# A change to a kernel

A Trainium2 kernel in Tile for eight cores. Each change is traced through the code before it is run; then its result is given, and at the end why.

## The inputs

From the reference program:

~~~python
kernel_name = 'mk_conv_attn_hybrid_d2_conv_nchw256_r2_97eb2b'
~~~

The reference program's inputs, by name, type and shape, before any split over the cores:

~~~text
x: bfloat16 [16, 128, 32, 32]
L0_conv_gamma: bfloat16 [128]
L0_conv_beta: bfloat16 [128]
L0_conv_run_mean: bfloat16 [128]
L0_conv_run_var: bfloat16 [128]
L0_conv_qkv_w: bfloat16 [384, 128]
L0_conv_qkv_b: bfloat16 [384]
L0_conv_out_w: bfloat16 [128, 128]
L0_conv_out_b: bfloat16 [128]
L1_attn_kln_weight: bfloat16 [8, 1, 16]
L1_attn_kln_bias: bfloat16 [8, 1, 16]
L1_attn_vln_weight: bfloat16 [8, 1, 16]
L1_attn_vln_bias: bfloat16 [8, 1, 16]
L1_ffn_gate_w: bfloat16 [128, 8]
L1_ffn_gate_b: bfloat16 [8]
L1_ffn_W1: bfloat16 [8, 128, 256]
L1_ffn_b1: bfloat16 [8, 256]
L1_ffn_W2: bfloat16 [8, 256, 128]
L1_ffn_b2: bfloat16 [8, 128]
~~~

## The kernel

This version passes the check below.

~~~python
import concourse.tile as tile
from concourse import mybir, bass
from concourse.masks import make_identity
from concourse.replica_groups import PhysicalAddress, get_dma_mask_from_physical, logical_to_physical_core_id
F32 = mybir.dt.float32
BF = mybir.dt.bfloat16
I32 = mybir.dt.int32
AF = mybir.ActivationFunctionType
ALU = mybir.AluOpType
AX = mybir.AxisListType
NB = 2
MANUAL = {mybir.EngineType.SP}
SCALE = 1.0 / (128.0 ** 0.5)
SAFE = 72.0
def input_shard_spec():
    return {"x": (("core_a", "core_b", "hbm"), None, None, None)}
def kernel(tc, ins, outs):
    nc = tc.nc
    x = ins["x"]
    out = outs[0]
    from contextlib import ExitStack
    with ExitStack() as ctx:
        cst = ctx.enter_context(tc.tile_pool(name="cst", bufs=1))
        big = ctx.enter_context(tc.tile_pool(name="big", bufs=2))
        wk = ctx.enter_context(tc.tile_pool(name="wk", bufs=2))
        ptp = ctx.enter_context(tc.tile_pool(name="ptp", bufs=5))
        pS = ctx.enter_context(tc.tile_pool(name="pS", bufs=2, space=bass.MemoryType.PSUM))
        pA = ctx.enter_context(tc.tile_pool(name="pA", bufs=1, space=bass.MemoryType.PSUM))
        snd = ctx.enter_context(tc.tile_pool(name="snd", bufs=1))
        dram = ctx.enter_context(tc.tile_pool(name="dram", bufs=2, space=bass.MemoryType.DRAM))
        pM = ctx.enter_context(tc.tile_pool(name="pM", bufs=2, space=bass.MemoryType.PSUM))
        if MANUAL:
            ctx.enter_context(tc.manual_schedule(engines=MANUAL))
        def mtile(dt, n):
            return pM.tile([128, n], dt, name="m", tag="m")
        bnp = cst.tile([128, 2], BF, name="bnp")
        Wn = cst.tile([128, 3, 128], BF, name="Wn")
        X = cst.tile([128, NB, 1024], BF, name="X")
        V1 = cst.tile([5, 128], BF, name="V1")
        V2 = cst.tile([19, 128], BF, name="V2")
        xv = x[:, :, :, :].rearrange("b c h w -> c b (h w)")
        def colap(name):
            return ins[name][:].rearrange("(c o) -> c o", o=1)
        def row(tl, r, name):
            nc.sync.dma_start(out=tl[r:r + 1, :], in_=ins[name][:].rearrange("(o c) -> o c", o=1))
        with nc.allow_non_contiguous_dma(reason="per-channel parameters"):
            nc.sync.dma_start(out=bnp[:, 0:1], in_=colap("L0_conv_run_var"))
            nc.scalar.dma_start(out=bnp[:, 1:2], in_=colap("L0_conv_gamma"))
        nc.sync.dma_start(out=Wn[:], in_=ins["L0_conv_qkv_w"][:, :].rearrange("(j p) c -> p j c", p=128))
        nc.scalar.dma_start(out=X[:, 0, 0:512], in_=xv[:, 0, 0:512])
        row(V1, 0, "L0_conv_run_mean")
        row(V1, 1, "L0_conv_beta")
        nc.sync.dma_start(
            out=V1[2:5, :].rearrange("t (h d) -> t h d", h=4),
            in_=ins["L0_conv_qkv_b"][:].rearrange("(h t d) -> t h d", h=4, t=3))
        nc.sync.dma_start(out=X[:, 0, 512:1024], in_=xv[:, 0, 512:1024])
        idb = cst.tile([128, 128], BF, name="idb")
        make_identity(nc, idb[:])
        ones = cst.tile([128, 128], BF, name="ones")
        epsc = cst.tile([128, 1], F32, name="epsc")
        nc.vector.memset(epsc[:], 1e-5)
        nc.vector.memset(ones[:], 1.0)
        QZ, EV = {}, {}
        for b in range(NB):
            QZ[b] = big.tile([128, 4, 1024], BF, name="QZ")
        nc.vector.memset(QZ[0][:].bitcast(F32), 0.0)
        row(V2, 0, "L0_conv_out_b")
        for nm, r in (("L1_attn_kln_weight", 1), ("L1_attn_kln_bias", 2)):
            nc.sync.dma_start(out=V2[r:r + 1, :], in_=ins[nm][:, :, :].rearrange("h o d -> o (h d)"))
        nc.sync.dma_start(out=V2[3:19, :], in_=ins["L1_ffn_b1"][:, :].rearrange("e (c p) -> (e c) p", p=128))
        nc.sync.dma_start(out=X[:, 1, :], in_=xv[:, 1, :])
        OWn = cst.tile([128, 128], BF, name="OWn")
        WVb = cst.tile([128, 128], BF, name="WVb")
        BVb = cst.tile([128, 128], BF, name="BVb")
        GW = cst.tile([128, 8], BF, name="GW")
        GBb = cst.tile([128, 8], BF, name="GBb")
        B2 = cst.tile([8, 128], BF, name="B2")
        W1 = cst.tile([128, 8, 256], BF, name="W1")
        W2 = cst.tile([128, 8, 2, 128], BF, name="W2")
        def late_loads():
            nc.sync.dma_start(out=OWn[:], in_=ins["L0_conv_out_w"][:, :])
            nc.sync.dma_start(out=WVb[:], in_=ins["L1_attn_vln_weight"][:, :, :].rearrange("h o d -> o (h d)").to_broadcast([128, 128]))
            nc.sync.dma_start(out=BVb[:], in_=ins["L1_attn_vln_bias"][:, :, :].rearrange("h o d -> o (h d)").to_broadcast([128, 128]))
            nc.sync.dma_start(out=GW[:], in_=ins["L1_ffn_gate_w"][:, :])
            nc.sync.dma_start(out=GBb[:], in_=ins["L1_ffn_gate_b"][:].rearrange("(o c) -> o c", o=1).to_broadcast([128, 8]))
            nc.sync.dma_start(out=B2[:], in_=ins["L1_ffn_b2"][:, :])
            nc.sync.dma_start(out=W1[:], in_=ins["L1_ffn_W1"][:, :, :].rearrange("e d h -> d e h"))
            nc.sync.dma_start(out=W2[:], in_=ins["L1_ffn_W2"][:, :, :].rearrange("e (c p) d -> p e c d", p=128))
        def rsqrt(y, v, shape, nm):
            sh = wk.tile(shape, I32, name=nm + "s")
            w = wk.tile(shape, F32, name=nm + "h")
            a = wk.tile(shape, F32, name=nm + "a")
            nc.vector.tensor_scalar(out=sh[:], in0=v.bitcast(I32), scalar1=1, scalar2=None, op0=ALU.logical_shift_right)
            nc.vector.tensor_scalar(out=y.bitcast(I32), in0=sh[:], scalar1=-1.0, scalar2=1597463007.0, op0=ALU.mult, op1=ALU.add)
            nc.vector.tensor_tensor(out=a[:], in0=y, in1=y, op=ALU.mult)
            nc.vector.tensor_tensor(out=w[:], in0=a[:], in1=v, op=ALU.mult)
            nc.vector.tensor_scalar(out=a[:], in0=w[:], scalar1=0.375526862, scalar2=-1.252149508, op0=ALU.mult, op1=ALU.add)
            nc.vector.tensor_tensor(out=a[:], in0=a[:], in1=w[:], op=ALU.mult)
            nc.vector.scalar_tensor_tensor(out=y, in0=a[:], scalar=1.876622830, in1=y, op0=ALU.add, op1=ALU.mult)
        sdv = cst.tile([128, 1], F32, name="sdv")
        warm = cst.tile([128, 1], F32, name="warm")
        nc.scalar.activation(warm[:], epsc[:], AF.Sqrt)
        nc.scalar.activation(sdv[:], bnp[:, 0:1], AF.Sqrt, bias=epsc[:, 0:1])
        nc.scalar.activation(warm[:], epsc[:], AF.Exp)
        nc.vector.reciprocal(out=sdv[:], in_=sdv[:])
        sg = cst.tile([128, 1], F32, name="sg")
        nc.vector.tensor_tensor(out=sg[:], in0=sdv[:], in1=bnp[:, 1:2], op=ALU.mult)
        wps = mtile(BF, 384)
        for j in range(3):
            nc.tensor.transpose(wps[:, j * 128:(j + 1) * 128], Wn[:, j, :], idb[:])
        wview = wps[:].rearrange("c (h t d) -> c t h d", h=4, t=3)
        WTs = cst.tile([128, 3, 128], BF, name="WTs")
        WTu = cst.tile([128, 3, 128], BF, name="WTu")
        for t in (1, 0):
            nc.vector.tensor_scalar(out=WTs[:, t, :].rearrange("c (h d) -> c h d", h=4), in0=wview[:, t], scalar1=sg[:, 0:1], scalar2=None, op0=ALU.mult)
        nc.vector.tensor_copy(out=WTu[:, 0, :].rearrange("c (h d) -> c h d", h=4), in_=wview[:, 0])
        bq = cst.tile([128, 3], F32, name="bq")
        cols = cst.tile([128, 5], F32, name="cols")
        cols2 = cst.tile([128, 19], F32, name="cols2")
        QT, KT, VA = {}, {}, {}
        def kmm(b, ck):
            p = mtile(F32, 512)
            nc.tensor.matmul(p[:], WTs[:, 1, :], X[:, b, ck * 512:(ck + 1) * 512], start=True, stop=True)
            return p
        def qkv_tiles(b):
            QT[b] = big.tile([128, 1024], BF, name="QT")
            KT[b] = big.tile([128, 1024], BF, name="KT")
            VA[b] = big.tile([128, 8, 4, 33], BF, name="VA")
            nc.gpsimd.memset(VA[b][:, :, :, 32:33], 1.0)
        def kev(b, ck, p):
            nc.vector.tensor_copy(out=KT[b][:, ck * 512:(ck + 1) * 512], in_=p[:])
        def qmm(b, ck):
            p = mtile(F32, 512)
            nc.tensor.matmul(p[:], WTs[:, 0, :], X[:, b, ck * 512:(ck + 1) * 512], start=True, stop=True)
            return p
        def qev(b, ck, p, act):
            c = slice(ck * 512, (ck + 1) * 512)
            if act:
                nc.scalar.activation(QT[b][:, c], p[:], AF.Identity, bias=bq[:, 0:1])
            else:
                nc.vector.tensor_scalar(out=QT[b][:, c], in0=p[:], scalar1=bq[:, 0:1], scalar2=None, op0=ALU.add)
            for h in range(4):
                nc.sync.dma_start(out=QZ[b][32 * h:32 * h + 32, h, c], in_=QT[b][32 * h:32 * h + 32, c])
        def vv_(b, g):
            p = mtile(F32, 512)
            for i in range(4):
                kt = g * 4 + i
                nc.tensor.matmul(p[:, i * 128:(i + 1) * 128], X[:, b, kt * 128:(kt + 1) * 128], WTs[:, 2, :], start=True, stop=True)
            nc.vector.tensor_copy(out=VA[b][:, g * 4:(g + 1) * 4, :, 0:32],
                                  in_=p[:].rearrange("p (k h d) -> p k h d", k=4, h=4))
        qkv_tiles(0)
        kp = kmm(0, 0)
        nc.scalar.activation(KT[0][:, 0:128], kp[:, 0:128], AF.Identity)
        vps = pA.tile([128, 8], BF, name="vps", tag="acc0")
        nc.tensor.transpose(vps[:, 0:5], V1[:], idb[0:5, 0:5])
        nc.vector.tensor_copy(out=cols[:], in_=vps[:, 0:5])
        tb0 = cst.tile([128, 1], F32, name="tb0")
        nc.vector.tensor_tensor(out=tb0[:], in0=sg[:], in1=cols[:, 0:1], op=ALU.mult)
        tb = cst.tile([128, 1], BF, name="tb")
        nc.vector.tensor_tensor(out=tb[:], in0=cols[:, 1:2], in1=tb0[:], op=ALU.subtract)
        bps = pA.tile([128, 4], F32, name="bps", tag="acc1")
        nc.tensor.matmul(bps[:, 0:1], WTu[:, 0, :], tb[:], start=True, stop=True)
        nc.vector.tensor_tensor(out=bq[:, 0:1], in0=bps[:, 0:1], in1=cols[:, 2:3], op=ALU.add)
        nc.scalar.activation(KT[0][:, 128:512], kp[:, 128:512], AF.Identity)
        for t, dst in ((2, WTs), (2, WTu)):
            if dst is WTs:
                nc.vector.tensor_scalar(out=dst[:, t, :].rearrange("c (h d) -> c h d", h=4), in0=wview[:, t], scalar1=sg[:, 0:1], scalar2=None, op0=ALU.mult)
            else:
                nc.vector.tensor_copy(out=dst[:, t, :].rearrange("c (h d) -> c h d", h=4), in_=wview[:, t])
        qp = qmm(0, 0)
        qev(0, 0, qp, True)
        late_loads()
        def qkv_rest0():
            vv_(0, 0)
            yield
            kp = kmm(0, 1)
            kev(0, 1, kp)
            yield
            vv_(0, 1)
            yield
            qp = qmm(0, 1)
            qev(0, 1, qp, False)
            yield
        def qkv1():
            qkv_tiles(1)
            for ck in range(2):
                kp = kmm(1, ck)
                yield
                kev(1, ck, kp)
                qp = qmm(1, ck)
                yield
                qev(1, ck, qp, False)
                vv_(1, ck)
                yield
        K = {}
        def consts():
            nc.gpsimd.memset(bm[:], 1.0)
            nc.gpsimd.affine_select(out=bm[:], in_=bm[:], compare_op=ALU.is_ge, fill=0.0, base=0,
                                    pattern=[[-16, 8], [0, 16]], channel_multiplier=1)
            nc.gpsimd.affine_select(out=bm[:], in_=bm[:], compare_op=ALU.is_ge, fill=0.0, base=15,
                                    pattern=[[16, 8], [0, 16]], channel_multiplier=-1)
            nc.gpsimd.memset(QZ[1][:], 0.0)
            for u in range(3):
                EV[u] = snd.tile([128, 8, 512 if u else 1024], BF, name=f"every{u}")
                nc.gpsimd.memset(EV[u][:], 0.0)
            yield
            nc.vector.tensor_scalar(out=Cm[:], in0=idb[:], scalar1=-1.0 / 128.0, scalar2=None, op0=ALU.add)
            nc.vector.scalar_tensor_tensor(out=RXd[:, 0:128], in0=bmf, scalar=-1.0 / 16.0, in1=idb[:], op0=ALU.mult, op1=ALU.add)
            for dd in D:
                nc.gpsimd.memset(dd[:, :, 136:144], 0.0)
            nc.vector.tensor_scalar(out=RXd[:, 128:136], in0=bm[:, :, 0], scalar1=0.25, scalar2=-1.0 / 32.0, op0=ALU.mult, op1=ALU.add)
            p = mtile(BF, 256)
            nc.tensor.transpose(p[:, 0:128], OWn[:], idb[:])
            nc.tensor.transpose(p[:, 128:147], V2[:], idb[0:19, 0:19])
            nc.vector.tensor_copy(out=RWt[:], in_=p[:, 0:128])
            nc.vector.tensor_copy(out=cols2[:], in_=p[:, 128:147])
            nc.vector.tensor_copy(out=esel[:], in_=idb[0:8, 0:3].unsqueeze(2).to_broadcast([8, 3, 128]))
            p = mtile(F32, 8)
            nc.tensor.matmul(p[:], Cm[:], GW[:], start=True, stop=True)
            nc.vector.tensor_copy(out=RXd[:, 136:144], in_=p[:])
            nc.vector.tensor_tensor(out=GL[:], in0=p[:], in1=RXd[:, 136:144], op=ALU.subtract)
            yield
            p = mtile(F32, 288)
            nc.tensor.matmul(p[:, 0:144], OWn[:], RXd[:], start=True, stop=True)
            nc.tensor.matmul(p[:, 144:272], OWn[:], Cm[:], start=True, stop=True)
            nc.tensor.matmul(p[:, 272:273], WTu[:, 2, :], tb[:], start=True, stop=True)
            nc.vector.tensor_copy(out=RWd[:], in_=p[:, 0:144])
            nc.vector.tensor_copy(out=RWc[:], in_=p[:, 144:272])
            bvc = cst.tile([128, 1], BF, name="bvc")
            nc.vector.tensor_tensor(out=bvc[:], in0=p[:, 272:273], in1=cols[:, 4:5], op=ALU.add)
            yield
            p = mtile(F32, 4)
            nc.tensor.matmul(p[:, 0:1], RWt[:], bvc[:], start=True, stop=True)
            obc = cst.tile([128, 1], F32, name="obc")
            nc.vector.tensor_tensor(out=obc[:], in0=p[:, 0:1], in1=cols2[:, 0:1], op=ALU.add)
            nc.vector.tensor_scalar(out=OBC[:], in0=ones[:], scalar1=obc[:, 0:1], scalar2=None, op0=ALU.mult)
            yield
            p = mtile(F32, 276)
            nc.tensor.matmul(p[:, 0:144], OBC[:], RXd[:], start=True, stop=True)
            nc.tensor.matmul(p[:, 144:272], OBC[:], idb[:], start=True, stop=True)
            nc.tensor.matmul(p[:, 272:273], Cm[:], OBC[:, 0:1], start=True, stop=True)
            nc.vector.tensor_copy(out=OBd[:], in_=p[:, 0:144])
            nc.vector.tensor_copy(out=OBt[:], in_=p[:, 144:272])
            nc.vector.tensor_copy(out=obm[:], in_=p[:, 272:273])
            yield
            kwc, kbc = cols2[:, 1:2], cols2[:, 2:3]
            t1 = wk.tile([128, 128], F32, name="a1")
            t2 = wk.tile([128, 128], F32, name="a2")
            nc.vector.scalar_tensor_tensor(out=t1[:], in0=WVb[:], scalar=1.0 / 1024.0, in1=bmf, op0=ALU.mult, op1=ALU.mult)
            nc.vector.scalar_tensor_tensor(out=t2[:], in0=BVb[:], scalar=1.0 / 1024.0, in1=bmf, op0=ALU.mult, op1=ALU.mult)
            nc.vector.tensor_scalar(out=kWV[:], in0=t1[:], scalar1=kwc, scalar2=None, op0=ALU.mult)
            nc.vector.tensor_scalar(out=bWV[:], in0=t1[:], scalar1=kbc, scalar2=None, op0=ALU.mult)
            nc.vector.tensor_scalar(out=kBV[:], in0=t2[:], scalar1=kwc, scalar2=None, op0=ALU.mult)
            nc.vector.tensor_scalar(out=t2[:], in0=t2[:], scalar1=kbc, scalar2=1024.0, op0=ALU.mult, op1=ALU.mult)
            nc.vector.tensor_tensor(out=C0[:], in0=t2[:], in1=idb[:], op=ALU.add)
            yield
        bm = cst.tile([128, 8, 16], F32, name="bm")
        bmf = bm[:].rearrange("p h d -> p (h d)")
        Cm = cst.tile([128, 128], BF, name="Cm")
        RXd = cst.tile([128, 144], BF, name="RXd")
        RWd = cst.tile([128, 144], BF, name="RWd")
        RWt = cst.tile([128, 128], BF, name="RWt")
        RWc = cst.tile([128, 128], BF, name="RWc")
        obm = cst.tile([128, 1], F32, name="obm")
        GX = RXd[:, 136:144]
        esel = cst.tile([8, 3, 128], BF, name="esel")
        GL = cst.tile([128, 8], BF, name="GL")
        D = [cst.tile([128, 4, 144], BF, name=f"d{g}") for g in range(2)]
        OBC = cst.tile([128, 128], BF, name="OBC")
        OBd = cst.tile([128, 144], F32, name="OBd")
        OBt = cst.tile([128, 128], F32, name="OBt")
        kWV = cst.tile([128, 128], F32, name="kWV")
        bWV = cst.tile([128, 128], F32, name="bWV")
        kBV = cst.tile([128, 128], F32, name="kBV")
        C0 = cst.tile([128, 128], F32, name="C0")
        AV = {}
        def attn(b):
            steps = [(qh, kt, p) for qh in range(2) for kt in range(8) for p in range(2)]
            St = {}
            def smm(i):
                qh, kt, p = steps[i]
                S = pS.tile([128, 2, 512], F32, name="S", tag="S")
                for j in range(2):
                    h = 2 * p + j
                    if (b == 0 and i < 8) or i % 4 == 3:
                        nc.tensor.matmul(S[:, j, :], KT[b][32 * h:32 * h + 32, kt * 128:(kt + 1) * 128],
                                         QT[b][32 * h:32 * h + 32, qh * 512:(qh + 1) * 512], start=True, stop=True)
                    else:
                        nc.tensor.matmul(S[:, j, :], KT[b][:, kt * 128:(kt + 1) * 128],
                                         QZ[b][:, h, qh * 512:(qh + 1) * 512], start=True, stop=True)
                St[i] = S
            smm(0)
            smm(1)
            acc = None
            for i, (qh, kt, p) in enumerate(steps):
                if kt == 0 and p == 0:
                    acc = [pA.tile([128, 4, 2, 33], F32, name=f"acc{q}", tag=f"acc{q}") for q in range(2)]
                PT = ptp.tile([128, 2, 512], BF, name="PT")
                nc.scalar.activation(PT[:], St.pop(i)[:], AF.Exp, scale=SCALE)
                if i + 2 < len(steps):
                    smm(i + 2)
                yield
                for j in range(2):
                    for qt in range(4):
                        nc.tensor.matmul(acc[p][:, qt, j, :], PT[:, j, qt * 128:(qt + 1) * 128], VA[b][:, kt, 2 * p + j, :],
                                         start=(kt == 0 and j == 0 and qt == 0), stop=(kt == 7), skip_group_check=True)
                if kt == 7:
                    if p == 0:
                        av = wk.tile([128, 4, 4, 32], BF, name="av")
                        AV[b, qh] = av
                    rc = wk.tile([128, 4, 2, 1], F32, name="rc")
                    nc.vector.reciprocal(out=rc[:], in_=acc[p][:, :, :, 32:33])
                    nc.vector.tensor_tensor(out=av[:, :, 2 * p:2 * p + 2, :], in0=acc[p][:, :, :, 0:32],
                                            in1=rc[:].to_broadcast([128, 4, 2, 32]), op=ALU.mult)
        hsel = cst.tile([128, 4], F32, name="hsel")
        Pm = (cst.tile([128, 2, 512], BF, name="Pm"), cst.tile([128, 8, 128], BF, name="PTm"))
        safe = cst.tile([128, 1], I32, name="safe")
        def guard():
            mx = cst.tile([128, 4], F32, name="mx")
            for b in range(NB):
                AVT[b] = big.tile([128, 1024], BF, name="AVT")
                nc.gpsimd.memset(AVT[b][:], 0.0)
                for n, t in ((0, QT[b]), (1, KT[b])):
                    nc.vector.tensor_reduce(out=mx[:, 2 * b + n:2 * b + n + 1], in_=t[:], axis=AX.X, op=ALU.max, apply_absolute_value=True)
                    yield
            nc.vector.tensor_reduce(out=hsel[:], in_=idb[:].rearrange("p (h d) -> p h d", h=4), axis=AX.X, op=ALU.add)
            pr = cst.tile([128, 2, 4], BF, name="pr")
            for b in range(NB):
                nc.vector.tensor_scalar(out=pr[:, b, :], in0=hsel[:], scalar1=mx[:, 2 * b:2 * b + 1], scalar2=mx[:, 2 * b + 1:2 * b + 2], op0=ALU.mult, op1=ALU.mult)
            p = mtile(F32, 8)
            nc.tensor.matmul(p[:], ones[:], pr[:].rearrange("p b h -> p (b h)"), start=True, stop=True)
            ok = cst.tile([128, 8], F32, name="ok")
            nc.vector.tensor_scalar(out=ok[:], in0=p[:], scalar1=SAFE / SCALE, scalar2=None, op0=ALU.is_le)
            nc.vector.tensor_reduce(out=safe[:], in_=ok[:], axis=AX.X, op=ALU.min)
            yield
            with tc.If(nc.values_load(safe[0:1, 0:1], min_val=0, max_val=1) < 1):
                for b in range(NB):
                    with tc.For_i(0, 8, 1) as i:
                        attn_max(b, i)
            yield
        def attn_max(b, i):
            q = bass.ds(i * 128, 128)
            av = wk.tile([128, 128], BF, name="avm")
            for h in range(4):
                S = [mtile(F32, 512) for j in range(2)]
                nm = wk.tile([128, 2], F32, name="nm")
                P, PT = Pm
                for j in range(2):
                    nc.tensor.matmul(S[j][:], QZ[b][:, h, q], KT[b][:, j * 512:(j + 1) * 512], start=True, stop=True)
                    nc.vector.tensor_reduce(out=nm[:, j:j + 1], in_=S[j][:], axis=AX.X, op=ALU.max)
                nc.vector.tensor_tensor(out=nm[:, 0:1], in0=nm[:, 0:1], in1=nm[:, 1:2], op=ALU.max)
                nc.vector.tensor_scalar(out=nm[:, 0:1], in0=nm[:, 0:1], scalar1=-SCALE, scalar2=None, op0=ALU.mult)
                for j in range(2):
                    nc.scalar.activation(P[:, j, :], S[j][:], AF.Exp, scale=SCALE, bias=nm[:, 0:1])
                for j in range(2):
                    tp = mtile(BF, 512)
                    for k in range(4):
                        nc.tensor.transpose(tp[:, k * 128:(k + 1) * 128], P[:, j, k * 128:(k + 1) * 128], idb[:])
                    nc.vector.tensor_copy(out=PT[:, 4 * j:4 * j + 4, :], in_=tp[:].rearrange("p (k c) -> p k c", k=4))
                acc = mtile(F32, 33)
                for kt in range(8):
                    nc.tensor.matmul(acc[:], PT[:, kt, :], VA[b][:, kt, h, :], start=(kt == 0), stop=(kt == 7))
                rc = wk.tile([128, 1], F32, name="rcm")
                nc.vector.reciprocal(out=rc[:], in_=acc[:, 32:33])
                nc.vector.tensor_scalar(out=av[:, 32 * h:32 * h + 32], in0=acc[:, 0:32], scalar1=rc[:, 0:1], scalar2=None, op0=ALU.mult)
            tp = mtile(BF, 128)
            nc.tensor.transpose(tp[:], av[:], idb[:])
            nc.vector.tensor_copy(out=AVT[b][:, q], in_=tp[:])
        AVT, NN, RR, TCT, LG, TG, T2 = {}, {}, {}, {}, {}, {}, {}
        T2B, U2T, CWT, CWB = {}, {}, {}, {}
        def p1(b, g):
            if g == 0:
                NN[b] = big.tile([128, 8, 132], BF, name="NN")
                RR[b] = big.tile([128, 8], F32, name="RR")
                TCT[b] = big.tile([128, 1024], BF, name="TCT")
                TG[b] = big.tile([128, 8, 8], F32, name="TG")
                T2[b] = big.tile([128, 8, 128], F32, name="T2")
                nc.gpsimd.memset(NN[b][:, :, 128:129], 1.0)
            av = AV[b, g]
            last = b == 1 and g == 1
            tp = mtile(BF, 512)
            for qt in range(4):
                nc.tensor.transpose(tp[:, qt * 128:(qt + 1) * 128], av[:, qt].rearrange("p h d -> p (h d)"), idb[:])
            nc.vector.copy_predicated(out=AVT[b][:, g * 512:(g + 1) * 512], mask=safe[:].to_broadcast([128, 512]), data=tp[:])
            yield
            d = D[g]
            sq = wk.tile([128, 4, 144], BF, name="sq")
            ss = wk.tile([128, 4, 9], F32, name="ss")
            for i2 in range(2):
                k = slice(i2 * 2, i2 * 2 + 2)
                p = mtile(F32, 288)
                for i in range(2):
                    tt = g * 4 + i2 * 2 + i
                    o = p[:, i * 144:(i + 1) * 144]
                    nc.tensor.matmul(o, X[:, b, tt * 128:(tt + 1) * 128], RXd[:], start=True, stop=False)
                    nc.tensor.matmul(o[:, 136:144], X[:, b, tt * 128:(tt + 1) * 128], GL[:], start=False, stop=False)
                    nc.tensor.matmul(o, AVT[b][:, tt * 128:(tt + 1) * 128], RWd[:], start=False, stop=True)
                pv = p[:].rearrange("p (k c) -> p k c", k=2)
                nc.vector.tensor_tensor(out=d[:, k, 0:136], in0=pv[:, :, 0:136],
                                        in1=OBd[:, 0:136].unsqueeze(1).to_broadcast([128, 2, 136]), op=ALU.add)
                nc.vector.tensor_tensor(out=TG[b][:, g * 4 + 2 * i2:g * 4 + 2 * i2 + 2, :], in0=pv[:, :, 136:144],
                                        in1=OBd[:, 136:144].unsqueeze(1).to_broadcast([128, 2, 8]), op=ALU.add)
                if last:
                    nc.scalar.activation(sq[:, k, :], d[:, k, :], AF.Square)
                else:
                    nc.gpsimd.tensor_tensor(out=sq[:, k, :], in0=d[:, k, :], in1=d[:, k, :], op=ALU.mult)
                yield
            for i2 in range(2):
                k = slice(i2 * 2, i2 * 2 + 2)
                nc.vector.tensor_reduce(out=ss[:, k, :], in_=sq[:, k, :].rearrange("p k (h d) -> p k h d", d=16), axis=AX.X, op=ALU.add)
            vv = wk.tile([128, 36], F32, name="vv")
            s1 = wk.tile([128, 4], F32, name="s1")
            yield
            nc.vector.tensor_reduce(out=s1[:], in_=ss[:], axis=AX.X, op=ALU.add)
            nc.vector.tensor_scalar(out=vv[:, 0:32].rearrange("p (k h) -> p k h", k=4), in0=ss[:, :, 0:8], scalar1=1.0 / 15.0, scalar2=None, op0=ALU.mult)
            nc.vector.tensor_scalar(out=vv[:, 32:36], in0=s1[:], scalar1=1.0 / 128.0, scalar2=1e-5, op0=ALU.mult, op1=ALU.add)
            yield
            rs = wk.tile([128, 36], F32, name="rs")
            rsqrt(rs[:], vv[:], [128, 36], "p1")
            nc.gpsimd.tensor_copy(out=RR[b][:, g * 4:(g + 1) * 4], in_=rs[:, 32:36])
            yield
            sd = wk.tile([128, 36], F32, name="sd")
            nc.vector.tensor_tensor(out=sd[:], in0=rs[:], in1=vv[:], op=ALU.mult)
            nc.vector.scalar_tensor_tensor(out=sd[:, 0:32].rearrange("p (k h) -> p k h", k=4),
                                           in0=sd[:, 32:36].unsqueeze(2).to_broadcast([128, 4, 8]), scalar=1e-5,
                                           in1=sd[:, 0:32].rearrange("p (k h) -> p k h", k=4), op0=ALU.mult, op1=ALU.add)
            nc.vector.reciprocal(out=sd[:, 0:32], in_=sd[:, 0:32])
            nc.vector.tensor_tensor(out=NN[b][:, g * 4:(g + 1) * 4, 0:128].rearrange("p k (h d) -> p k h d", d=16),
                                    in0=d[:, :, 0:128].rearrange("p k (h d) -> p k h d", d=16),
                                    in1=sd[:, 0:32].rearrange("p (k h) -> p k h", k=4).unsqueeze(3).to_broadcast([128, 4, 8, 16]), op=ALU.mult)
            yield
        def tok(b, g):
            c = slice(g * 512, (g + 1) * 512)
            p = mtile(F32, 512)
            nc.tensor.matmul(p[:], Cm[:], X[:, b, c], start=True, stop=False)
            nc.tensor.matmul(p[:], RWc[:], AVT[b][:, c], start=False, stop=True)
            last = b == 1 and g == 1
            if last:
                nc.scalar.activation(TCT[b][:, c], p[:], AF.Identity, bias=obm[:, 0:1])
            else:
                nc.vector.tensor_scalar(out=TCT[b][:, c], in0=p[:], scalar1=obm[:, 0:1], scalar2=None, op0=ALU.add)
            yield
            p = mtile(F32, 512)
            for i in range(4):
                tt = g * 4 + i
                o = p[:, i * 128:(i + 1) * 128]
                nc.tensor.matmul(o, X[:, b, tt * 128:(tt + 1) * 128], idb[:], start=True, stop=False)
                if last:
                    nc.tensor.matmul(o, OBC[:], idb[:], start=False, stop=False)
                nc.tensor.matmul(o, AVT[b][:, tt * 128:(tt + 1) * 128], RWt[:], start=False, stop=True)
            if last:
                nc.scalar.activation(T2[b][:, g * 4:g * 4 + 4, :], p[:].rearrange("p (k c) -> p k c", k=4), AF.Identity)
            for i2 in range(0 if last else 2):
                k = slice(i2 * 2, i2 * 2 + 2)
                nc.vector.tensor_tensor(out=T2[b][:, g * 4 + i2 * 2:g * 4 + i2 * 2 + 2, :], in0=p[:].rearrange("p (k c) -> p k c", k=4)[:, k],
                                        in1=OBt[:].unsqueeze(1).to_broadcast([128, 2, 128]), op=ALU.add)
            yield
        MB = {}
        def kv(b):
            n = NN[b]
            G = mtile(F32, 132)
            Sb = mtile(F32, 128)
            for tt in range(8):
                nc.tensor.matmul(G[:, 0:129], n[:, tt, 0:128], n[:, tt, 0:129], start=(tt == 0), stop=(tt == 7))
                if tt == 3:
                    yield
            for tt in range(8):
                nc.tensor.matmul(Sb[:], ones[:], n[:, tt, 0:128], start=(tt == 0), stop=(tt == 7))
            a1 = wk.tile([128, 128], F32, name="a1")
            a2 = wk.tile([128, 128], F32, name="a2")
            a3 = wk.tile([128, 128], F32, name="a3")
            sdc = wk.tile([128, 1], F32, name="sdc")
            nc.vector.tensor_copy(out=sdc[:], in_=G[:, 128:129])
            nc.vector.tensor_tensor(out=a1[:], in0=G[:, 0:128], in1=kWV[:], op=ALU.mult)
            nc.vector.scalar_tensor_tensor(out=a2[:], in0=kBV[:], scalar=sdc[:, 0:1], in1=C0[:], op0=ALU.mult, op1=ALU.add)
            nc.vector.tensor_tensor(out=a3[:], in0=Sb[:], in1=bWV[:], op=ALU.mult)
            nc.vector.tensor_tensor(out=a1[:], in0=a1[:], in1=a2[:], op=ALU.add)
            Mb = wk.tile([128, 128], BF, name="Mb")
            nc.vector.tensor_tensor(out=Mb[:], in0=a1[:], in1=a3[:], op=ALU.add)
            yield
            MB[b] = Mb
        def gate_kv(b):
            LG[b] = wk.tile([128, 8], BF, name="LG")
            LT = wk.tile([128, 128], BF, name="LT")
            mp = mtile(F32, 128)
            nc.tensor.matmul(mp[:], MB[b][:], idb[:], start=True, stop=True)
            nc.vector.tensor_copy(out=LT[:], in_=mp[:])
            yield
            mp = mtile(F32, 8)
            nc.tensor.matmul(mp[:], LT[:], GX, start=True, stop=True)
            nc.vector.tensor_copy(out=LG[b][:], in_=mp[:])
            yield
        def p2(b, g0, G):
            bc = [128, G, 8]
            nm = f"_{G}"
            if g0 == 0:
                T2B[b] = NN[b][:, :, 0:128]
                U2T[b] = big.tile([128, 1024], BF, name="U2T")
                CWT[b] = big.tile([8, 1024], BF, name="CWT")
                CWB[b] = big.tile([128, 8, 1024], BF, name="CWB")
            t2 = T2[b][:, g0:g0 + G, :]
            st = wk.tile([128, G, 6], F32, name="st2" + nm)
            mv = wk.tile([128, G, 2], F32, name="mv2" + nm)
            gk = gate_kv(b) if g0 == 0 else iter(())
            for h in range(G // 4):
                p = mtile(F32, 512)
                for i in range(4):
                    tt = g0 + h * 4 + i
                    nc.tensor.matmul(p[:, i * 128:(i + 1) * 128], TCT[b][:, tt * 128:(tt + 1) * 128], MB[b][:], start=True, stop=True)
                next(gk, None)
                for i in range(4):
                    k = h * 4 + i
                    nc.vector.scalar_tensor_tensor(out=t2[:, k, :], in0=p[:, i * 128:(i + 1) * 128], scalar=RR[b][:, g0 + k:g0 + k + 1],
                                                   in1=t2[:, k, :], op0=ALU.mult, op1=ALU.add)
                    nc.vector.bn_stats(out=st[:, k, :], in_=t2[:, k, :])
                    if i == 1:
                        next(gk, None)
                        yield
                yield
            next(gk, None)
            lp = mtile(F32, 8 * G)
            for i in range(G):
                tt = g0 + i
                nc.tensor.matmul(lp[:, i * 8:(i + 1) * 8], TCT[b][:, tt * 128:(tt + 1) * 128], LG[b][:], start=True, stop=True)
            for i in range(G):
                nc.vector.bn_aggr(out=mv[:, i, :], in_=st[:, i, :])
            nc.gpsimd.tensor_copy(out=T2B[b][:, g0:g0 + G, :], in_=t2)
            vv = wk.tile([128, G], F32, name="vv2" + nm)
            nc.vector.tensor_scalar(out=vv[:], in0=mv[:, :, 1], scalar1=1e-5, scalar2=None, op0=ALU.add)
            r = wk.tile([128, G], F32, name="r2" + nm)
            yield
            rsqrt(r[:], vv[:], [128, G], "p2" + nm)
            u2 = wk.tile([128, G, 128], BF, name="u2" + nm)
            def T(n_, sh=bc):
                return wk.tile(sh, F32, name=n_ + nm)
            def TT(o, a, b_, op):
                nc.vector.tensor_tensor(out=o, in0=a, in1=b_, op=op)
            lg = T("lg")
            TT(lg[:], lp[:].rearrange("p (k e) -> p k e", e=8), RR[b][:, g0:g0 + G].unsqueeze(2).to_broadcast(bc), ALU.mult)
            TT(lg[:], lg[:], TG[b][:, g0:g0 + G, :], ALU.add)
            def norm(h, act):
                if act:
                    nb = T("nb", [128, 4])
                    nc.vector.scalar_tensor_tensor(out=nb[:], in0=mv[:, 4 * h:4 * h + 4, 0], scalar=-1.0, in1=r[:, 4 * h:4 * h + 4], op0=ALU.mult, op1=ALU.mult)
                for i in range(4 * h, 4 * h + 4):
                    if act:
                        nc.scalar.activation(u2[:, i, :], t2[:, i, :], AF.Identity, scale=r[:, i:i + 1], bias=nb[:, i - 4 * h:i - 4 * h + 1])
                    else:
                        nc.vector.tensor_scalar(out=u2[:, i, :], in0=t2[:, i, :], scalar1=mv[:, i, 0:1], scalar2=r[:, i:i + 1], op0=ALU.subtract, op1=ALU.mult)
                yield
                up = mtile(BF, 512)
                for i in range(4):
                    nc.tensor.transpose(up[:, i * 128:(i + 1) * 128], u2[:, 4 * h + i, :], idb[:])
                c = slice((g0 + 4 * h) * 128, (g0 + 4 * h + 4) * 128)
                if act:
                    nc.scalar.activation(U2T[b][:, c], up[:], AF.Identity)
                else:
                    nc.vector.tensor_copy(out=U2T[b][:, c], in_=up[:])
                yield
            def gate():
                TT(lg[:], lg[:], r[:].unsqueeze(2).to_broadcast(bc), ALU.mult)
                TT(lg[:], lg[:], GBb[:].unsqueeze(1).to_broadcast(bc), ALU.add)
                v8 = T("v8")
                for i in range(G):
                    nc.vector.max(out=v8[:, i, :], in_=lg[:, i, :])
                z = T("z")
                TT(z[:], lg[:], v8[:, :, 0:1].to_broadcast(bc), ALU.subtract)
                th = T("th")
                nc.scalar.activation(th[:], z[:], AF.Tanh, scale=0.5)
                nc.vector.memset(v8[:, :, 2:8], 3e38)
                yield
                lr = T("lr")
                for i in range(G):
                    nc.vector.match_replace(out=lr[:, i, :], in_to_replace=v8[:, i, :], in_values=lg[:, i, :], imm_value=3e38)
                TT(lr[:], lr[:], lg[:], ALU.not_equal)
                ex = T("ex")
                nc.vector.tensor_scalar(out=ex[:], in0=th[:], scalar1=-1.0, scalar2=1.0, op0=ALU.mult, op1=ALU.add)
                nc.vector.reciprocal(out=ex[:], in_=ex[:])
                nc.vector.scalar_tensor_tensor(out=ex[:], in0=th[:], scalar=1.0, in1=ex[:], op0=ALU.add, op1=ALU.mult)
                yield
                sm = T("smx", [128, G])
                nc.vector.tensor_reduce(out=sm[:], in_=ex[:], axis=AX.X, op=ALU.add)
                nc.vector.reciprocal(out=sm[:], in_=sm[:])
                TT(ex[:], ex[:], lr[:], ALU.mult)
                cw = wk.tile(bc, BF, name="cw" + nm)
                TT(cw[:], ex[:], sm[:].unsqueeze(2).to_broadcast(bc), ALU.mult)
                yield
                return cw
            def spread(h, cw):
                c = slice((g0 + 4 * h) * 128, (g0 + 4 * h + 4) * 128)
                cp = mtile(BF, 512)
                for i in range(4):
                    nc.tensor.transpose(cp[0:8, i * 128:(i + 1) * 128], cw[:, 4 * h + i, :], idb[:])
                nc.vector.tensor_copy(out=CWT[b][:, c], in_=cp[0:8, :])
                cd = dram.tile([8, 512], BF, name="cd")
                nc.sync.dma_start(out=cd[:], in_=CWT[b][:, c])
                near = 3 if b == 1 and g0 + h == 0 else 0
                for e0, e1 in ((3, 5), (5, 8)) if near else ((0, 2), (2, 4), (4, 6), (6, 8)):
                    nc.sync.dma_start(out=CWB[b][:, e0:e1, c],
                                      in_=cd[e0:e1, :].unsqueeze(0).to_broadcast([128, e1 - e0, 512]))
                yield
                for e in range(near):
                    p = mtile(F32, 512)
                    nc.tensor.matmul(p[:], esel[:, e, :], CWT[b][:, c], start=True, stop=True)
                    nc.scalar.activation(CWB[b][:, e, c], p[:], AF.Identity)
                    yield
            if b == 1:
                yield from norm(0, g0 > 0)
            cw = yield from gate()
            for h in range(G // 4):
                yield from spread(h, cw)
            if b == 0:
                for h in range(G // 4):
                    yield from norm(h, False)
        UNITS = [(0, (0, 1)), (1, (0,)), (1, (1,))]
        ov = out[:, :, :, :].rearrange("(r b) c h w -> b c r (h w)", b=2)
        steps = [(u, k) for u in range(3) for k in range(16 if u == 0 else 8)]
        ZT, HM, Y = {}, {}, {}
        LAG = 3
        def w1(i):
            u, k = steps[i]
            b, gs = UNITS[u]
            zt = pS.tile([128, 2, 512], F32, name="zt", tag="S")
            for j in range(2):
                e, hc, g = (k // 2, k % 2, gs[j]) if len(gs) == 2 else (k, j, gs[0])
                nc.tensor.matmul(zt[:, j, :], W1[:, e, hc * 128:(hc + 1) * 128], U2T[b][:, g * 512:(g + 1) * 512], start=True, stop=True)
            ZT[i] = zt
        def yinit(u):
            b, gs = UNITS[u]
            Y[u] = {}
            for g in gs:
                y = pA.tile([128, 512], F32, name=f"y{g}", tag=f"acc{g}")
                nc.tensor.matmul(y[:], B2[:], CWT[b][:, g * 512:(g + 1) * 512], start=True, stop=False, skip_group_check=True)
                for i in range(4):
                    nc.tensor.matmul(y[:, i * 128:(i + 1) * 128], T2B[b][:, g * 4 + i, :], idb[:], start=False, stop=False, skip_group_check=True)
                Y[u][g] = y
        def gelu(i):
            u, k = steps[i]
            b, gs = UNITS[u]
            zt = ZT.pop(i)
            ht = ptp.tile([128, 2, 512], BF, name="ht")
            hm = ptp.tile([128, 2, 512], BF, name="hm")
            if len(gs) == 2:
                nc.scalar.activation(ht[:], zt[:], AF.Gelu, bias=cols2[:, 3 + k:4 + k])
                cwb = CWB[b][:, k // 2, :].rearrange("p (j t) -> p j t", j=2)
            else:
                for j in range(2):
                    nc.scalar.activation(ht[:, j, :], zt[:, j, :], AF.Gelu, bias=cols2[:, 3 + 2 * k + j:4 + 2 * k + j])
                cwb = CWB[b][:, k, gs[0] * 512:(gs[0] + 1) * 512].unsqueeze(1).to_broadcast([128, 2, 512])
            HM[i] = hm
            eng = nc.gpsimd if (u == 0 and k % 2 == 1) else nc.vector
            eng.tensor_tensor(out=hm[:], in0=ht[:], in1=cwb, op=ALU.mult)
        def w2(i):
            u, k = steps[i]
            b, gs = UNITS[u]
            if k == 0:
                yinit(u)
            hm = HM.pop(i)
            n = 16 if u == 0 else 8
            for j in range(2):
                e, hc, g = (k // 2, k % 2, gs[j]) if len(gs) == 2 else (k, j, gs[0])
                last = k == n - 1 and (len(gs) == 2 or j == 1)
                nc.tensor.matmul(Y[u][g][:], W2[:, e, hc, :], hm[:, j, :], start=False, stop=last, skip_group_check=True)
            if k == n - 1:
                finish(u)
        def finish(u):
            b, gs = UNITS[u]
            T = 512 * len(gs)
            mine = snd.tile([128, T], BF, name=f"mine{u}")
            for n, g in enumerate(gs):
                if u == 0:
                    nc.scalar.activation(mine[:, n * 512:(n + 1) * 512], Y[u][g][:], AF.Identity)
                elif u == 1:
                    nc.vector.tensor_copy(out=mine[:], in_=Y[u][g][:])
                else:
                    nc.vector.tensor_copy(out=mine[:, 0:256], in_=Y[u][g][:, 0:256])
                    nc.scalar.activation(mine[:, 256:512], Y[u][g][:, 256:512], AF.Identity)
            MINE[u] = mine
            PEND.append(u)
        PEND = []
        MINE = {}
        def write_out():
            while PEND:
                u = PEND.pop(0)
                b, gs = UNITS[u]
                T = 512 * len(gs)
                cc = CC[0]
                recv = cc.sems[u]
                for arm in tc.SwitchCoreId([mybir.EngineType.Pool], n=128):
                    rank = arm.logical % 8
                    to, total = None, 0
                    for r in range(8):
                        phys = logical_to_physical_core_id(arm.logical - rank + r)
                        if r == 0:
                            to = PhysicalAddress.from_phys(phys, node_id=0)
                        total += bin(get_dma_mask_from_physical(phys, to.phys)).count("1")
                    cc.remote_dma(EV[u][:, rank, :], MINE[u][:], remote_sem=recv,
                                  dma_engine_mask=get_dma_mask_from_physical(arm.pa.phys, to.phys),
                                  pid=to.pnc, routing_id=to.rid)
                    if rank == 0:
                        cc.wait_inc(recv, total, acquire=[EV[u][:]])
                for h, eng in ((0, nc.sync), (1, nc.scalar if u == 2 else nc.sync)):
                    eng.dma_start(out=ov[b][:, 4 * h:4 * h + 4, gs[0] * 512:gs[0] * 512 + T], in_=EV[u][:, 4 * h:4 * h + 4, :])
        def ffn():
            w1(0)
            w1(1)
            for i in range(len(steps)):
                yield
                gelu(i)
                if i + 2 < len(steps):
                    w1(i + 2)
                if i >= LAG:
                    w2(i - LAG)
            for i in range(len(steps) - LAG, len(steps)):
                w2(i)
        def chain(*gens):
            for g in gens:
                yield from g
        def urgent(gen, offset):
            while True:
                with tc.high_priority(offset):
                    try:
                        next(gen)
                    except StopIteration:
                        return
                yield
        def drive(main, bg, per):
            n = 0.0
            for _ in main:
                n += per
                while n >= 1:
                    n -= 1
                    next(bg, None)
        def drain(bg):
            for _ in bg:
                pass
        def zipped(a, b):
            for x in a:
                yield
                next(b, None)
                yield
            yield from b
        with tc.block(schedule_with_timeline_sim=True):
            a0 = attn(0)
            bg = chain(qkv_rest0(), consts(), qkv1(), guard())
            for i in range(16):
                next(a0)
                next(bg, None)
            drain(bg)
            drive(a0, chain(p1(0, 0), tok(0, 0)), 0.7)
            a1 = attn(1)
            first = urgent(chain(p1(0, 1), kv(0), tok(0, 1), p2(0, 0, 8)), 150)
            for i in range(17):
                next(a1)
                next(first, None)
            drive(a1, zipped(first, urgent(chain(p1(1, 0), tok(1, 0)), 150)), 1.7)
            drain(first)
            bg = urgent(chain(p1(1, 1), kv(1), tok(1, 1), p2(1, 0, 4), p2(1, 4, 4)), None)
            drive(ffn(), bg, 1.5)
            drain(bg)
        CC = [ctx.enter_context(tc.collective(replica_groups=[list(range(8))], shared_outs=[EV[u][:] for u in range(3)], sems=3))]
        write_out()
~~~

## The check

Each version is built for the chip and then run in the instruction-level simulator with its race detector on. The run must end, and the outputs must be finite and agree with the reference within bounds. A version can fail by a data race, a semaphore race, a deadlock, NaN or inf, wrong values, a read of memory that it has not written, or a refusal by the build. The simulator fills memory that was never written with NaN and refuses most reads of bytes that still belong to an earlier tile. Tile gives a tile its slot at its first write; tiles of one tag take their slots in the order in which the code first writes them, while other ready work may be reordered; a deadlock over slots is found when the kernel is built. The race detector takes semaphore waits and drains, with what follows from them, as order. Queue order serves between TensorE's matmuls and transposes, except in the row-tile case below; on another engine it does not order a compute instruction's write after an earlier compute instruction's read, whatever the distance. It also counts as data races, when nothing orders them, two engines on one PSUM bank and 32-partition quadrant, reads included; two matmuls from different row tiles of one tiling mode into one bank and quadrant; and two Pool instructions in which different Q7 cores both read or both write the same 16 partitions, the cores being counted from each operand's start partition. A wait on an engine's compute instruction covers its earlier compute instructions. Most reads of SBUF or PSUM bytes last written under another tensor's name are refused, padding included.

## Change 1, to the kernel above

~~~diff
--- before.py
+++ after.py
@@ -605,7 +605,7 @@
                     nc.scalar.activation(CWB[b][:, e, c], p[:], AF.Identity)
                     yield
             if b == 1:
-                yield from norm(0, g0 > 0)
+                yield from norm(0, False)
             cw = yield from gate()
             for h in range(G // 4):
                 yield from spread(h, cw)
@@ -740,6 +740,11 @@
                 next(b, None)
                 yield
             yield from b
+        def staged(a, b, n):
+            for _ in range(n):
+                next(a)
+                yield
+            yield from zipped(a, b)
         with tc.block(schedule_with_timeline_sim=True):
             a0 = attn(0)
             bg = chain(qkv_rest0(), consts(), qkv1(), guard())
@@ -755,8 +760,8 @@
                 next(first, None)
             drive(a1, zipped(first, urgent(chain(p1(1, 0), tok(1, 0)), 150)), 1.7)
             drain(first)
-            bg = urgent(chain(p1(1, 1), kv(1), tok(1, 1), p2(1, 0, 4), p2(1, 4, 4)), None)
-            drive(ffn(), bg, 1.5)
+            bg = urgent(chain(p1(1, 1), kv(1), tok(1, 1), staged(p2(1, 0, 4), p2(1, 4, 4), 5)), None)
+            drive(ffn(), bg, 2.6)
             drain(bg)
         CC = [ctx.enter_context(tc.collective(replica_groups=[list(range(8))], shared_outs=[EV[u][:] for u in range(3)], sems=3))]
         write_out()
~~~

### Trace

1. The diff by hunk.
 - Hunk 1: `norm(0, g0 > 0)` becomes `norm(0, False)` for b == 1. For `p2(1, 4, 4)` it moves `u2_4` and the `U2T[1]` copy from ScalarE to VectorE and drops tag `nb_4`.
 - Hunk 2: adds generator `staged`; no buffers of its own.
 - Hunk 3: `p2(1,0,4)` (call it A) and `p2(1,4,4)` (B) overlap after five steps of A, and the drive rate goes from 1.5 to 2.6. Touched, among others: pool tag `m` (2 banks), wk tags ending in `_4`, `cd`, and the code position of writes to `U2T[1]`, `CWT[1]`, `CWB[1]`, `T2[1]`, `T2B[1]`.

2. Hunk 1, operands. The non-act line is `nc.vector.tensor_scalar(out=u2[:, i, :], in0=t2[:, i, :], scalar1=mv[:, i, 0:1], scalar2=r[:, i:i + 1], op0=ALU.subtract, op1=ALU.mult)`. Both pointer scalars are F32, which satisfies the Trainium skill's Vector page on two scalars sharing a dtype. All operands start at partition 0. With G = 4 and h = 0, i runs 0..3, inside `mv` [128,4,2] and `r` [128,4]. Algebra: (t2 − mean)·r equals t2·r + (−mean·r). The copy `U2T[b][:, c]` reads BF PSUM `up`, a single PSUM input, with c = 512:1024. Legal and equal in value.

3. Hunk 2, generator mechanics. Yields in A: 2 in the matmul loop, 1 before `rsqrt`, 2 in `norm`, 3 in `gate`, 1 in `spread`, 3 in the `near` loop: 12. B has near = 0, so 9. `next(a)` five times cannot raise StopIteration. A's fifth yield follows the `U2T` copy for columns 0:512.

4. Hunk 3, code positions. p1(1,1) yields 7 times, kv(1) 2, tok(1,1) 2: eleven. A1..A5 are steps 12..16. Then `zipped`: A6=17, B1=18, A7=19, B2=20, A8=21, B3=22, A9=23, B4=24, A10=25, B5=26, A11=27, B6=28, A12=29, B7=30, B8=31, B9=32.

5. Could ffn read unit 1 or 2 data before the code writes it? After main yield i, about 2.6(i+1) steps have run: 2 at i=0, 18 at i=6, 33 at i=12. The first read of `U2T[1]` is `w1(16)`, at i=14. `CWB[1]` is first read by `gelu(16)` at i=16, and `CWT[1]`/`T2B[1]` by `yinit(1)` at i=19. All 32 steps precede i=14, so every reader follows its writer.

6. What does B1 need? `TCT[1]` columns 512:1024 and `T2[1][:, 4:8]` come from tok(1,1), step 11. `MB[1]` is set in kv. `LG[1]` is copied inside A1, because the second `next(gk, None)` sits before A1's yield. `U2T`, `CWT`, `CWB` entries are created at A1. B's `gk` is empty. `RR[1]` and `TG[1]` columns 4:8 come from p1(1,1). No early read remains.

7. Can tag `m`, with two slots, lock? Order of first writes: p_B (18), lp_B (22), cp_A (23), p_A10 (25), up_B (26), p_A11 (27), p_A12 (29), cp_B (32). p_B is held over 18–20 and A7 allocates none. lp_B is held until B4 at 24; cp_A uses the second slot and is emptied by the `CWT` copy in its own step. p_A10 and up_B are each emptied in their steps. lp_B's reader needs `r` and `RR`, neither of which awaits a later `m` tile. At most two are held; no cycle.

8. wk tags with suffix `_4`: `st2`, `mv2`, `vv2`, `r2`, `u2`, `lg`, `v8`, `z`, `th`, `lr`, `ex`, `smx`, `cw`, and `rsqrt`'s three, are each taken once by A and once by B; bufs=2 gives each its own slot, so A's `cw` survives B's work. p2(0,0,8) uses `_8`.

9. SP is under `manual_schedule`, so does its code order still hold? A9 issues the `cd` store and two `CWB` loads; B9 issues its own after. ffn issues none. For data, each load waits only on its preceding `cd`, and no SP DMA waits on a later one. The two b = 0 users of `cd` come earlier.

10. PSUM conflicts: each `m` tile fills its own bank, and reuse waits for the evacuating read. The K=8 `esel` matmuls' operands start at partition 0, as do those of the other matmuls and transposes into `m`, so there are no differing row tiles among them. Tile B writes `T2B[1][:, 4:8]` into `NN[1]` after kv's reads, tracked by tile.

11. Weighing: no certain or possible fault was met. The riskiest new access is lp_B held while cp_A is allocated; `nc.vector.tensor_copy(out=CWT[b][:, c], in_=cp[0:8, :])` frees cp_A without needing lp_B. The forecast is a pass.

Verdict before the run: it passes the check (chance of passing: 91 in 100).

### Result

The version passed the check.

## Why change 1 passed

A near version read memory that it had not written, or went out of bounds:

~~~text
concourse.bass_interp.WorkerFailure: Worker process crashed during simulation: 1 (exit code 1), 2 (exit code 1), 3 (exit code 1), 4 (exit code 1), 5 (exit code 1), 6 (exit code 1), 7 (exit code 1), 8 (exit code 1)
Worker 1 raised RuntimeError: Attempt to read data for sbuf tensor CWB_2135 (id: 261) accessed memory that's uninitialized
(The other workers' errors are in this exception's `raised`, and on stderr.)
~~~

From that version to this one:

~~~diff
--- before.py
+++ after.py
@@ -762,5 +762,5 @@
             drain(first)
             bg = urgent(chain(p1(1, 1), kv(1), tok(1, 1), staged(p2(1, 0, 4), p2(1, 4, 4), 5)), None)
-            drive(ffn(), bg, 1.5)
+            drive(ffn(), bg, 2.6)
             drain(bg)
         CC = [ctx.enter_context(tc.collective(replica_groups=[list(range(8))], shared_outs=[EV[u][:] for u in range(3)], sems=3))]
~~~

Tile derives dependencies from the accesses traced so far, so a read traced before its write gets no wait. `drive` therefore decides correctness: before `gelu(i)`, floor(per × (i+1)) background steps have been traced.

The tightest reader is `gelu(18)`, which reads `CWB[1][:, 2, 0:512]`. Its writer is `nc.scalar.activation(CWB[b][:, e, c], p[:], AF.Identity)` for e = 2, in the twelfth step of `p2(1, 0, 4)`. `staged(..., 5)` delays that step: eleven steps come first, five more run alone, and the rest alternate with `p2(1, 4, 4)`. The writer lands on step 29.

In the near version, `drive(ffn(), bg, 1.5)` gives floor(28.5) = 28 steps before `gelu(18)`, one short. The e = 0 and e = 1 writers, on steps 25 and 27, are just in time: 25 and 27 steps are done. The message names an uninitialized read of `CWB_2135`. It does not give the instruction or slice, so `gelu(18)` is the likely reader.

`drive(ffn(), bg, 2.6)` traces 31 steps by i = 11 and all 32 by i = 12, before `w1(16)` at i = 14. The kernel before the change used 1.5 safely because `p2(1, 0, 4)` ran unmixed and its twelfth step was step 23. The rule comes from the code's tracing order; the message confirms it.

On a chip. No chip run of this version is shown, and a pass in the simulator leaves that open.

The trace in hindsight. The outcome was reached by the right cause. Step 5 decided it: its counts of 2, 18 and 33 steps at i = 0, 6 and 12 recount correctly, as does step 4's interleaving with the e = 2 writer at 29. At least two details are false, without effect on the verdict. Step 7 says that the reader of `lp_B` needs `r`, but that `TT` line reads only `lp` and `RR`. Step 6 puts the write of `TCT[1]` on step 11, but it is traced on step 10, and only `T2[1]` is on step 11. Step 11 put the main risk on `lp_B` and `cp_A` sharing tag `m`; the near run shows the drive rate was what the staging depended on, though step 5 had closed it. The pass settles steps 7 and 9 for this build: no slot or queue deadlock. Step 8 also stands. No step rested on left-out lines.

To carry over. When generators that emit Tile code are interleaved or delayed, recount for each slice the step that writes it against the steps driven before its reader; a rate that sufficed for the unmixed order can fall one step short.
